# A change to a kernel

A Trainium2 kernel in raw Bass. Each change is traced through the code before it is run; then its result is given, and at the end why.

## The inputs

From the reference program:

~~~python
kernel_name = 'mk_flamingo_gated_d4_seqx_r8_6b1b33'
~~~

The reference program's inputs, by name, type and shape:

~~~text
x: float32 [4, 256, 256]
ctx_2048: float32 [4, 512, 256]
mask_BxS2_ik0: int32 [4, 512]
mask_BxS2_bk0: bool [4, 512]
g_xattn: float32 [4]
g_ffn: float32 [4]
L0_xattn_Wq: float32 [256, 256]
L0_xattn_bq: float32 [256]
L0_xattn_Wk: float32 [256, 256]
L0_xattn_bk: float32 [256]
L0_xattn_Wv: float32 [256, 256]
L0_xattn_bv: float32 [256]
L0_xattn_Wo: float32 [256, 256]
L0_xattn_bo: float32 [256]
L0_xattn_ln_gamma: float32 [256]
L0_xattn_ln_beta: float32 [256]
L0_xattn_residual_scale: float32 []
L0_ffn_gate_w: float32 [8, 256]
L0_ffn_w_gate: float32 [8, 256, 176]
L0_ffn_w_up: float32 [8, 256, 176]
L0_ffn_w_down: float32 [8, 176, 256]
L0_ffn_shgate_w: float32 [256]
L0_ffn_shw_gate: float32 [256, 352]
L0_ffn_shw_up: float32 [256, 352]
L0_ffn_shw_down: float32 [352, 256]
L1_ffn_router_w: float32 [256, 8]
L1_ffn_shared_gate: float32 [256, 256]
L1_ffn_shared_up: float32 [256, 256]
L1_ffn_shared_down: float32 [256, 256]
L1_ffn_w_gate: float32 [8, 256, 128]
L1_ffn_w_up: float32 [8, 256, 128]
L1_ffn_w_down: float32 [8, 128, 256]
L2_xattn_wq: float32 [256, 256]
L2_xattn_bq: float32 [256]
L2_xattn_wkv: float32 [512, 256]
L2_xattn_bkv: float32 [512]
L2_xattn_wp: float32 [256, 256]
L2_xattn_bp: float32 [256]
L2_ffn_up_weight: float32 [1024, 256]
L2_ffn_down_weight: float32 [256, 1024]
L2_ffn_up_scale: float32 [1024]
L2_ffn_down_scale: float32 [256]
L2_ffn_output_scale: float32 [1]
L3_xattn_context_lens: int32 [1]
L3_xattn_Wq: float32 [256, 256]
L3_xattn_bq: float32 [256]
L3_xattn_gq: float32 [256]
L3_xattn_Wk: float32 [256, 256]
L3_xattn_bk: float32 [256]
L3_xattn_gk: float32 [256]
L3_xattn_Wv: float32 [256, 256]
L3_xattn_bv: float32 [256]
L3_xattn_Wk_img: float32 [256, 256]
L3_xattn_bk_img: float32 [256]
L3_xattn_gk_img: float32 [256]
L3_xattn_Wv_img: float32 [256, 256]
L3_xattn_bv_img: float32 [256]
L3_xattn_Wo: float32 [256, 256]
L3_xattn_bo: float32 [256]
L3_ffn_gate_w: float32 [16, 256]
L3_ffn_w1: float32 [16, 352, 256]
L3_ffn_w2: float32 [16, 256, 176]
L3_ffn_shared_w1: float32 [704, 256]
L3_ffn_shared_w2: float32 [256, 352]
~~~

## The kernel

This version passes the check below. Parts that the changes do not touch are left out, as marked.

~~~python
from contextlib import ExitStack
import numpy as np
import concourse.bass as bass
from concourse import mybir
F32 = mybir.dt.float32
F32R = mybir.dt.float32r
I32 = mybir.dt.int32
U8 = mybir.dt.uint8
ACT = mybir.ActivationFunctionType
ALU = mybir.AluOpType
AX = mybir.AxisListType
P = 128
D = 256
KC = D // P
B = 4
S = 256
M = 512
T = B * S // P
QT = S // P
KT = M // P
NH = 16
HD = D // NH
NP = NH // 2
# ... lines 24 to 37 left out
TILES = [-(-u // P) for u in UNITS]
ROUTED = [0, 1, 3]
SHARED_FIRST = {0: False, 1: True, 3: False}
BG, BU, BD, BW = 0, D, 2 * D, 3 * D
# ... lines 42 to 44 left out
RAWS = 3
# ... lines 46 to 54 left out
FIRST_BUFFER = {0: 1, 2: 0, 3: 1}
# ... lines 56 to 59 left out
GATE_BANKS, UP_BANKS = (5, 6), (7, 4)
LATE_BANKS = (2, 3)
SPARE_BANKS = UP_BANKS
FIRST_SUMS, SECOND_SUMS = (0, 1), (2, 3)
LATE = {0: ("dt", "dd", "ot", "oe", "wo", "wd", "wr", "wn"), 2: ("dt", "dd", "ot", "oe", "wo", "wd", "wn"),
        3: ("dt", "dd", "ot", "oe", "wo", "wd")}
HOOKS = [{1: [("late", "dt", 0), ("late", "dd", 0)], 2: [("late", "dt", 1), ("late", "dd", 1)],
         3: [("late", "ot"), ("late", "oe")], 4: [("late", "wo")], 5: [("late", "wd")],
         6: [("late", "wr"), ("late", "wn"), ("statistics", 1)], 7: [("root", 1), ("normal", 1)],
         8: [("turn", 1), ("halves", 1)], 9: [("logits", 1), ("route", 1, 0), ("route", 1, 1)],
         10: [("route", 1, 2)], 11: [("weights", 1)], 12: [("combine", 1)], 15: [("add", 0)],
         16: [("mem", "scale"), ("extra", 0), ("extra", 1)], 17: [("mem", "round")],
         18: [("mem", "diag"), ("mem", "whole")], 19: [("mem", "spread")], 20: [("mem", "normal")],
         21: [("mem", "turn")], 22: [("mem", "context0"), ("mem", "spread1")],
         23: [("mem", "context1"), ("mem", "normal1")], 24: [("mem", "mask"), ("mem", "turn1")],
         25: [("mem", "kept")]},
         {-1: [("logits", 0), ("route", 0, 0), ("route", 0, 1), ("route", 0, 2)],
         0: [("weights", 0), ("combine", 0), ("extra", 0), ("statistics", 1), ("root", 1)], 1: [("normal", 1)],
         2: [("turn", 1), ("halves", 1)], 3: [("logits", 1)], 4: [("route", 1, 0)],
         5: [("route", 1, 1)], 6: [("route", 1, 2)], 7: [("weights", 1)], 9: [("combine", 1)],
# ... lines 80 to 87 stand in the diff
         6: [("statistics", 1)], 7: [("root", 1), ("normal", 1)], 8: [("turn", 1)], 9: [("halves", 1)],
         10: [("logits", 1)], 11: [("route", 1, 0)], 12: [("route", 1, 1)], 13: [("route", 1, 2)],
         14: [("weights", 1)], 16: [("combine", 1)], 26: [("add", 0)]}]
LEADS = {2: {9: [("au", 0), ("kt", 0, 0), ("kt", 0, 1), ("ke", 0, 0), ("ke", 0, 1), ("kw", 0)],
         12: [("ln", 0)], 13: [("lm", 0)], 14: [("xt", 0), ("xe", 0)],
         15: [("q", 0), ("kk", 0, 2), ("ln", 1)],
# ... lines 94 to 105 stand in the diff
HALVES = 2
JJ = NP // HALVES
HALF_UNITS = UNITS_OF_BATCH // HALVES
# ... lines 109 to 112 left out
RING_A = {0: (5,), 2: (2, 3, 5), 3: (2, 3)}
RING_B = {0: (3, 6, 7), 2: (6, 7), 3: (5, 6, 7)}
PREP = {
    0: [("kt", 0, -36.8), ("ke", 0, -28.6), ("kt", 1, -27.6), ("ke", 1, -27.3), ("kw", None, -27.2),
        ("ln", None, -32.8), ("lm", None, -29.4), ("xt", None, -27.4), ("xe", None, -26.8), ("q", None, -24),
        ("qe", None, -19.6), ("qw", None, -19.5), ("kr", 0, -15), ("qr", 0, -17.2), ("kr", 1, -12.4),
        ("qr", 1, -8.8), ("v", 0, -16), ("ve", 0, -15.7), ("v", 1, -11.6), ("ve", 1, -7.7)],
    2: [("kt", 0, -28.8), ("ke", 0, -28.6), ("kt", 1, -27.5), ("ke", 1, -27.4), ("kw", None, -25.4),
        ("ln", None, -43.4), ("lm", None, -36.3), ("xt", None, -33.6), ("xe", None, -31.2), ("q", None, -24.4),
        ("kk", 2, -24.4), ("tq", None, -21.2), ("qe", None, -20.6), ("qw", None, -17.6), ("kr", 0, -21),
        ("qr", 0, -4.8), ("kr", 1, 5.9), ("qr", 1, -1.9), ("v", 0, 7.6), ("ve", 0, 8.2), ("v", 1, 10.6),
        ("ve", 1, 10.6)],
    3: [("ln", None, -43.8), ("lm", None, -35), ("xt", None, -32.2), ("xe", None, -31.6), ("kp", 0, -31.4),
        ("sq", 0, -31.4), ("kk", 0, -28.6), ("tk", 0, -27.6), ("te", 0, -23.6), ("kp", 1, -28.4), ("sq", 1, -27),
        ("kk", 1, -25), ("tk", 1, -24), ("te", 1, -22.8), ("kw", None, -22.6), ("q", None, -25), ("sq", 2, -23.5),
        ("kk", 2, -21.4), ("tq", None, -19.2), ("qe", None, -18.6), ("qw", None, -17.2), ("kr", 0, -14.4),
# ... lines 129 to 137 stand in the diff
    2: [("dt", 0, 1.8), ("dd", 0, 2.4), ("dt", 1, 4.4), ("dd", 1, 4.4), ("ot", None, 13.3), ("oe", None, 13.8),
        ("wo", None, 17.4), ("wd", None, 18.2), ("wn", None, 20.2)],
    3: [("dt", (0, 0), 4.6), ("dd", (0, 0), 5.2), ("dt", (0, 1), 5.6), ("dd", (0, 1), 6.2), ("dt", (1, 0), 6.6),
# ... lines 141 to 144 left out
FOLLOW = {0: (17.6, 4.6, 10, 19), 2: (30.2, 9.2, 0, 0), 3: (25.6, 9.2, 16, 22)}
CHAINS = {
    0: ["kt0 kt1", "kt0 ke0 ke1 kw kr0 kr1", "kt1 ke1", "ln lm xt xe q qe qw qr0 qr1", "v0 v1", "v0 ve0 ve1", "v1 ve1",
# ... lines 148 to 154 stand in the diff
    place = {(st[0] + "".join(str(i) for i in st[2:]), st[1]): n for n, st in enumerate(steps) if len(st) > 1}
    for c in range(B):
        for chain in CHAINS[blk]:
            names = chain.split()
# ... lines 159 to 164 stand in the diff
    for c in range(B - 1):
        assert place["wd" if blk == 3 else "wn", c] < place["dd00", c + 1], (blk, c)
    asked = [st for st in steps if st[0] in ("ln", "ms") or (blk == 0 and st[0] == "wd")]
    taken = [("wd",) + st[1:] if st[0] == "wr" else st for st in steps if st[0] in ("ln", "ms", "wr")]
    assert asked == taken, blk
MISC = {"au": -20, "ng": 0.9, "nt": 2.1, "ne": 2.3, "nw": 2.4, "nr": 2.5, "cl": 1.4, "ev": 0.3, "fx": 3.5, "fw": 3, "fe": 1.2, "lg": 4.6, "ro1": 1.5, "ro2": 3.5, "ce": .8}
def order(blk):
# ... lines 172 to 175 left out
    led = [step for steps in LEADS.get(blk, {}).values() for step in steps]
    def at(pos, *step):
        if step in led:
            pos = -20000 + led.index(step)
        put.append((pos, len(put), step))
    for c in range(B):
        r = UNITS_OF_BATCH * c
        if c < 2:
# ... lines 184 to 191 stand in the diff
        if peak:
            for k in range(UNITS_OF_BATCH):
                at(r + k, "mx", c, k)
# ... lines 195 to 210 left out
        for name, arg, off in FINISH[blk]:
            if c == B - 1 and name in LATE[blk]:
                off = 10000 * (1 + LATE[blk].index("dt" if name == "dd" else name)) + off
            arg = () if arg is None else arg if isinstance(arg, tuple) else (arg, 0)
            at(done + off, name, c, *arg)
# ... lines 216 to 230 left out
FILLS_A = ("dt", "wo")
FILLS_B = ("xt", "kt", "q", "kp", "tk", "tq", "v", "nt", "ot")
HI_STEPS = {0: ("xe", "ke", "qe", "oe"), 2: ("ke", "qe"), 3: ("xe", "te", "qe", "oe")}
LO_STEPS = ("xe", "ke", "te", "qe", "oe")
FILLS_F = ("ft", "lg", "ct")
def emptied(blk, fill):
    name, b = (fill + (0,))[0:2]
    rest = fill[2:]
# ... lines 239 to 244 left out
    if name == "xt":
        return "lo_done", ("xe", b)
    if name == "kt":
        return "lo_done", ("ke", b) + rest
    if name == "tk":
        return "lo_done", ("te", b) + rest
    if name == "tq" or (name == "q" and blk == 0):
        return "lo_done", ("qe", b)
    if name == "q":
        return "kn_done", ("kk", b, 2)
    if name == "kp":
        return "kn_done", ("kk", b) + rest
    if name == "ot":
        return "lo_done", ("oe", b)
    if name == "v":
        return "v_done", ("ve", b) + rest
# ... lines 261 to 266 left out
    return "mx_done", fill
class Plan:
    def __init__(self, blk):
        self.blk, self.steps = blk, order(blk)
        check_order(blk, self.steps)
        raised = {"lo_done": LO_STEPS, "hi_done": HI_STEPS[blk], "kn_done": ("kk",), "v_done": ("ve",),
                  "nm_done": ("ne",), "dt_done": ("dd",), "wo_done": ("wd",), "mx_done": ("mx",),
                  "a_full": FILLS_A, "b_full": FILLS_B, "mx_full": ("mx",), "ss_done": ("sq",)}
# ... lines 275 to 283 left out
        led = LEADS.get(blk, {})
        self.lead = {n: some for n, some in led.items()}
        first = [st for some in led.values() for st in some]
        assert first == self.steps[:len(first)], blk
        self.steps = self.steps[len(first):len(self.steps) - len(self.late)]
        self.bank, self.before, self.left = {}, {}, {}
        turn = {}
        early = [st for n, some in led.items() if n < TILES[blk - 1] + 2 for st in some]
        self.lead_left = {}
        for st in first:
            if st[0] in FILLS_A + FILLS_B:
                ring = SPARE_BANKS if blk == 3 else SECOND_SUMS if st in early else FIRST_SUMS
                bank = self.bank[st] = ring[turn.get(ring, 0) % 2]
                turn[ring] = turn.get(ring, 0) + 1
                if bank in self.lead_left:
                    self.before[st] = self.lead_left[bank]
                elif ring != SPARE_BANKS:
                    self.before[st] = ("f_acc", 4) if ring == FIRST_SUMS else ("f_cth", 2)
                kind, by = emptied(blk, st)
                self.lead_left[bank] = kind, self.count[kind, by]
        turn = {}
        self.left.update(self.lead_left)
        self.score_before = {}
        for st in self.steps + self.late:
            if st[0] == "sc" and st[1] == 0 and st[2] < len(SCORE_BANKS[blk]) and SCORE_BANKS[blk][st[2]] in self.left:
                self.score_before[st] = self.left[SCORE_BANKS[blk][st[2]]]
            if st[0] in FILLS_A + ("mx",) + FILLS_B + FILLS_F:
                ring = RING_A[blk] if st[0] in FILLS_A + ("mx",) else RING_B[blk]
                if st[0] == "mx" and st[1] == 0 and st[2] < FIRST_MAXIMA[blk]:
                    ring = FIRST_SUMS + SECOND_SUMS
                if st in self.late:
                    ring = LATE_BANKS
                bank = self.bank[st] = ring[turn.get(ring, 0) % len(ring)]
                turn[ring] = turn.get(ring, 0) + 1
                if bank in self.left:
                    self.before[st] = self.left[bank]
                elif bank in SCORE_BANKS[blk] and st in self.late:
                    self.before[st] = ("p_exp", UNITS_OF_BATCH * B)
# ... lines 322 to 325 left out
        for st in [st for some in self.lead.values() for st in some] + self.steps + self.late:
# ... lines 327 to 331 left out
def flamingo(nc, a, out):
    first = -(-nc.sbuf_base // 64) * 64
    top = [0]
    def at(name, offset, shape, dt=F32):
        return nc.alloc_sbuf_tensor_at(name, shape, dt, offset=first + offset)
    def size(shape, dt=F32):
        return int(np.prod(shape[1:])) * (1 if dt == U8 else 4)
    def sb(name, shape, dt=F32):
        offset = top[0]
        top[0] += -(-size(shape, dt) // 32) * 32
        assert first + top[0] <= nc.sbuf_usable_end, name
# ... lines 343 to 351 left out
    kst = [at(f"keys{i}", KREG + i * 16384, [P, NP, M], F32R) for i in range(2)]
# ... lines 353 to 355 left out
    QREG = region(32768)
    qst = [at(f"queries{i}", QREG + i * 16384, [P, 2, NP, S], F32R) for i in range(2)]
# ... lines 358 to 361 left out
    PREG = region(24576)
    probs = at("probs", PREG, [P, 3, 2, 4, S])
    ff_raw = at("ff_raw", PREG, [P, RAWS, BW])
# ... lines 365 to 370 stand in the diff
    w_hi = sb("w_hi", [P, 6, KC, D], F32R)
    WL = region(12288)
    w_lo = at("w_lo", WL, [P, 6, KC, D], F32R)
# ... lines 374 to 378 left out
    qt_st = at("queries_turned", SREG + 8192, [P, 2, 2, S], F32R)
# ... lines 380 to 388 left out
    o_t = at("o_t", OREG, [P, G, 2 * S])
# ... lines 390 to 394 left out
    for i in range(2):
        k, q = KREG + 16384 * i, QREG + 16384 * i
        ff_tensors.append({
# ... lines 398 to 401 left out
            "wh0": at(f"ff_wh0{i}", k, [P, BW], F32R),
# ... lines 403 to 405 left out
            "first": [at(f"ff_first{i}{n}", q + 8192 + 4096 * n, [P, BW]) for n in range(2)] +
                     [at(f"ff_first{i}2", q + (4096, 1024)[i], [P, BW])]})
    ct_raw = [at(f"ct_raw{b}", (PREG, OREG)[b // 2] + b % 2 * 4096, [P, KC, M]) for b in range(B)]
    kn = sb("kn", [P, 2, D])
# ... lines 410 to 412 left out
    xt_hi = sb("xt_hi", [P, KC, S], F32R)
    xt_lo = sb("xt_lo", [P, KC, S], F32R)
    o_n = sb("o_n", [P, QT, D])
    ot_hi, ot_lo = xt_hi, xt_lo
    mt_hi = [xt_hi, at("mt_hi", SREG + 8192, [P, KC, S], F32R)]
    mt_lo = [xt_lo, at("mt_lo", SREG + 10240, [P, KC, S], F32R)]
# ... lines 419 to 424 left out
    ident_raw = at("ident_raw", PREG + 22528, [P, P])
# ... lines 426 to 434 left out
    ve = sb("ve", [P, T])
# ... lines 436 to 449 left out
    sems = {}
# ... lines 451 to 454 left out
    kd = nc.dram_tensor("keys_out", (B, 2, 2, HD, NP, M), F32, kind="Internal").ap()
    qd = nc.dram_tensor("queries_out", (B, 2, 3, HD, NP, S), F32, kind="Internal").ap()
# ... lines 457 to 470 left out
        if (kind, blk) not in counted:
            counted[kind, blk] = sum(attention_events(kind, g) for g in (0, 2, 3) if g < blk)
        return counted[kind, blk]
    ATTENTION_EVENTS = (
        "xn_done a_full b_full hi_done lo_done ss_done kn_done v_done nm_done dt_done wo_done "
        "st_full p_exp p_done mx_full mx_done o_full o_done neg_done on_done pw_in pw_out").split()
    FF_EVENTS = (
        "f_xn f_xt f_hi f_lo f_rt f_cb f_ct f_cth f_pin f_pout f_gf f_sd f_sw f_uf f_hm f_hh "
        "f_hr f_dd f_w1h f_w1r f_w2h f_w2r f_acc f_gh f_gl f_re f_ree").split()
    MEMORY_EVENTS = ("c_xn c_xt c_hi c_lo c_cnh c_cnl c_sf c_mx c_pn c_tf c_th c_tl c_pv c_x c_pin c_pout "
                     "c_mr q_int q_t q_tc q_diag q_sp q_sc").split()
# ... lines 482 to 488 stand in the diff
    for name in ATTENTION_EVENTS + FF_EVENTS + MEMORY_EVENTS + LOADS + START + CHAINS:
        sem(name)
    chain = {"dve": 0, "pool": 0}
# ... lines 492 to 501 left out
    def passes(eng, dst, lhs, rhs, start=True, stop=True, groups=KC):
# ... lines 503 to 508 left out
                n += 1
        return last
    zeroed = [0]
    def zero_stack(eng, stack):
# ... lines 513 to 518 stand in the diff
        return 16 * ({0: 2, 2: 4, 3: 8}[blk] - 2 * which)
    def attention(blk):
        peak = blk != 0
        two = blk == 3
# ... lines 523 to 556 left out
        def wait_bank(eng, st):
            if st in plan.before:
                kind, n = plan.before[st]
# ... lines 560 to 563 left out
        def bank(st):
            return psum[:, plan.bank[st], :]
        def wait_readers(eng, st, names):
            for kind, n in plan.readers(st, names).items():
                w(eng, kind, n)
        def buf(b):
            return (FIRST_BUFFER[blk] + b) % 2
# ... lines 571 to 573 left out
        def add_bias(eng, dst, mat, m=P, stop=True):
# ... lines 575 to 581 left out
                    lambda c: ctx_lo[:, c, b * M + lo_:b * M + hi_]]
        def key_bias(m):
            return bias_c[:, (0 if blk == 0 else 4) + m:(0 if blk == 0 else 4) + m + 1]
        def wait_loaded(eng, b, ph):
# ... lines 586 to 592 stand in the diff
                for mat, m in mats:
                    last = passes(eng, dst[0:m], mm_lhs(m), parts(mat), stop=(blk, mat) not in BIAS)
                    if (blk, mat) in BIAS:
                        last = add_bias(eng, dst[0:m], mat, m)
# ... lines 597 to 631 left out
            def xt(st):
# ... lines 633 to 635 left out
                for c in range(KC):
                    for qt in range(QT):
                        last = eng.transpose(bank(st)[:, c * S + qt * P:c * S + (qt + 1) * P],
                                             xn[:, qt, c * P:(c + 1) * P], ident)
                then(last, "b_full")
            def queries(st):
# ... lines 642 to 644 left out
                w(eng, "lo_done", plan.count["lo_done", ("xe", b)])
                wait_bank(eng, st)
                if blk == 0:
                    for m in range(2):
                        last = passes(eng, bank(st)[:, m * S:(m + 1) * S], parts(WQ, slice(m * P, (m + 1) * P)),
# ... lines 650 to 716 left out
            def maxima(st):
                _, b, k = st
                pair, m, qt = k // 4, k // 2 % 2, k % 2
                if b == 0 and k == 0 and FIRST_MAXIMA[blk]:
                    wait(eng, "f_acc", ACC_DONE[blk] - T // 2)
                if b == 0 and k == (2 if FIRST_MAXIMA[blk] else 0):
                    wait(eng, "f_acc", ACC_DONE[blk])
# ... lines 724 to 756 left out
            def do(st):
# ... lines 758 to 785 left out
                elif st[0] == "ft":
                    wait_bank(eng, st)
                    ff_parts[blk].turn(eng, 0, st[1], plan.bank[st])
# ... lines 789 to 795 left out
        def act(eng, between={}):
            def copy_hi(st, fill, dst, src=None):
                filled(eng, fill)
                then(eng.activation(dst, bank(fill) if src is None else src, ACT.Copy), "hi_done")
            def keys_hi(st):
                _, b, i = st
                if b and i == 0:
                    eng.wait_ge(sems["d_kw"], written(b - 1))
                if blk and b == 0 and i == 0:
                    ff_wait(eng, blk - 1, *(("f_xt", 2 * KC) if two else ("f_ct", 2)))
                if blk != 3:
                    fill = ("kt", b, i)
                    filled(eng, fill)
                    then(eng.activation(kt_st[:, i, 1, :], bank(fill), ACT.Identity, bias=key_bias(i)), "hi_done")
                else:
                    fill = ("tk", b, i)
                    copy_hi(st, fill, kt_st[:, :, 1, 2 * P * i:2 * P * (i + 1)],
                            bank(fill).rearrange("p (m c) -> p m c", m=2))
            def queries_hi(st):
                b = st[1]
                if b:
                    eng.wait_ge(sems["d_qw"], written(b - 1))
                elif blk == 2:
                    eng.wait_ge(sems["d_wm"], weights_written(1, 0))
                if blk:
                    copy_hi(st, ("tq", b), qt_st[:, :, 0, :], bank(("tq", b)).rearrange("p (m c) -> p m c", m=2))
                    return
                fill = ("q", b)
                filled(eng, fill)
                for m in range(2):
                    ins = eng.activation(qt_st[:, m, 0, :], bank(fill)[:, m * S:(m + 1) * S], ACT.Identity,
                                         bias=bias_c[:, 2 + m:3 + m])
                then(ins, "hi_done")
            def turned_hi(st, fill, dst):
                wait_readers(eng, st, ("q", "wo"))
                copy_hi(st, fill, dst[:, :, :].rearrange("p c t -> p (c t)"))
# ... lines 832 to 841 stand in the diff
                _, b, i = st
                fill = ("v", b, i)
                filled(eng, fill)
                if i == 0:
                    w(eng, "o_full", PARTS * (b - 1))
                def put(slot, kts, scale=1.0):
                    src = bank(fill)[:, kts[0] * D:(kts[-1] + 1) * D].rearrange("p (s h c) -> p s h c", c=HD, h=NH)
# ... lines 849 to 857 left out
            def maxima_turned(st):
                _, b, ph = st
                n = HALVES * (B * (layer - 1) + b) + ph
                if n:
                    eng.wait_ge(sems["d_nw"], 16 * n)
# ... lines 863 to 884 left out
            def evacuate(c, g):
# ... lines 886 to 890 left out
                wd = nparts * S
                then(eng.activation(o_t[:, g, 0:wd], psum[:, SUM_BANK, 0:wd], ACT.Copy), "o_done")
            def do(st):
                if st[0] in ("ke", "te"):
                    keys_hi(st)
                elif st[0] == "qe":
                    queries_hi(st)
                elif st[0] == "xe" and blk != 2:
                    turned_hi(st, ("xt", st[1]), xt_hi)
# ... lines 900 to 926 left out
        def pool_root(eng, n, src, dst, width, times=None):
# ... lines 928 to 933 left out
        def pool(eng, between={}):
# ... lines 935 to 947 left out
            def keys_in(b, ph):
                wait_buffer(b, ph)
                eng.wait_ge(sems["d_kw"], written(b))
                pairs = slice(JJ * ph, JJ * (ph + 1))
                for m in range(2):
                    src, r = kd[b, m, :, :, pairs, :].rearrange("s r j c -> (s r) j c"), 64 * m
                    move(kst[buf(b)][r:r + 2 * HD, pairs, :], src, f"d_r{buf(b)}{ph}")
                    move(kst[buf(b)][r + 2 * HD:r + AUG, pairs, :], src[HD:2 * HD], f"d_r{buf(b)}{ph}")
            def queries_in(b, ph):
                wait_buffer(b, ph)
                eng.wait_ge(sems["d_qw"], written(b))
                if blk and b == 0:
                    eng.wait_ge(sems["d_aq"], 16 * B)
                pairs = slice(JJ * ph, JJ * (ph + 1))
                slots = 3 if peak else 2
                for m in range(2):
                    src, r = qd[b, m, 0:slots, :, pairs, :].rearrange("s r j c -> (s r) j c"), 64 * m
                    move(qst[buf(b)][r:r + HD, m, pairs, :], src[0:HD], f"d_r{buf(b)}{ph}")
                    move(qst[buf(b)][r + HD:r + HD * (slots + 1), m, pairs, :], src, f"d_r{buf(b)}{ph}")
            def maxima_in(b, ph):
                eng.wait_ge(sems["d_nw"], 16 * (HALVES * (B * (layer - 1) + b) + ph + 1))
# ... lines 969 to 971 left out
                for m in range(2):
                    r = 64 * m + AUG
                    move(qst[buf(b)][r:r + n, m, pairs, :], turned[m], f"d_nr{ph}")
            n = 0
            def do(st):
                nonlocal n
                if st[0] == "au" and blk and st[1] == 1:
                    pass
                elif st[0] == "au" and (blk or st[1]):
                    if two and st[1] == 0:
                        attention_over(eng, 2, "st_full")
                        eng.wait_ge(sems["d_kept"], 16)
                    constant_rows(st[1])
                elif st[0] == "kr":
                    keys_in(st[1], st[2])
                elif st[0] == "qr":
# ... lines 988 to 994 left out
                elif st[0] == "ln":
                    pool_root(eng, n, ve[:, 0:QT], rstd[:, 0:QT], QT)
                    n += 1
                elif st[0] == "ms":
# ... lines 999 to 1002 left out
                elif st[0] == "wr":
                    pool_root(eng, n, ve[:, 2:2 + QT], rstd[:, 2:2 + QT], QT)
                    n += 1
                if st in between:
# ... lines 1007 to 1013 stand in the diff
            roots = [0]
            root_of = {}
            def dl(ins):
# ... lines 1017 to 1021 left out
            def quantize(src, slot):
# ... lines 1023 to 1027 left out
                for qt in range(QT):
                    ins = eng.tensor_scalar(src[:, qt, :], src[:, qt, :], small[:, slot + 2 + qt:slot + 3 + qt],
                                            MAGIC, ALU.mult, ALU.add)
                dl(ins)
                return eng.tensor_scalar(src[:, :, :], src[:, :, :], -MAGIC, 127.0, ALU.add, ALU.min)
# ... lines 1033 to 1036 left out
            def ln(st):
# ... lines 1038 to 1040 left out
                if blk:
                    ff_wait(eng, blk - 1, "f_acc", QT * (b + 1))
# ... lines 1043 to 1048 left out
                ask_root(eng.tensor_scalar(ve[:, 0:QT], mv[:, 0:QT, 1], LN_EPS, None, ALU.add), st)
            def lm(st):
                b = st[1]
                w(eng, "pw_out", root_of[("ln", b)])
                if b:
                    filled(eng, ("xt", b - 1))
# ... lines 1055 to 1061 left out
            def mean_square(st):
                _, b, i = st
                w(eng, "ss_done", plan.count["ss_done", ("sq", b, i)])
                pair = slice(2 * i, 2 * i + 2)
                ask_root(eng.tensor_scalar(rms[:, 1, pair], rms[:, 0, pair], 1.0 / D, RMS_EPS, ALU.mult, ALU.add),
                         st)
            def normal(st):
                _, b, i = st
                fill = ("q", b) if i == 2 else ("kp", b, i)
# ... lines 1071 to 1076 stand in the diff
                        if i:
                            eng.wait_ge(sems["d_rows3"], 32)
                    gains = ((R3_KI, R3_KI), (R3_MIX, R3_K), (R3_Q, R3_Q))[i]
                    for k in range(2):
                        ins = eng.scalar_tensor_tensor(kn[:, k, :], bank(fill)[:, k * D:(k + 1) * D],
                                                       rms[:, 2, 2 * i + k:2 * i + k + 1],
                                                       rows[:, gains[k], :], ALU.mult, ALU.mult)
                else:
                    wait_readers(eng, st, ("tq",))
                    filled(eng, fill)
                    sc = x_slot(b)
                    for k in range(2):
                        ins = eng.scalar_tensor_tensor(kn[:, k, :], bank(fill)[:, k * D:(k + 1) * D],
# ... lines 1090 to 1092 left out
                    ins = eng.tensor_tensor(kn[:, :, :], kn[:, :, :],
                                            rows[:, 0:1, :].to_broadcast([P, 2, D]), ALU.add)
# ... lines 1095 to 1097 left out
            def keys_lo(st):
                _, b, i = st
                w(eng, "hi_done", plan.count["hi_done", st])
                if blk != 3:
                    ins = eng.scalar_tensor_tensor(kt_st[:, i, 0, :], bank(("kt", b, i)), key_bias(i),
                                                   kt_st[:, i, 1, :].bitcast(F32), ALU.add, ALU.subtract)
                else:
                    cols = slice(2 * P * i, 2 * P * (i + 1))
                    ins = less(kt_st[:, :, 0, cols], bank(("tk", b, i)).rearrange("p (m c) -> p m c", m=2),
                               kt_st[:, :, 1, cols])
                then(ins, "lo_done")
            def queries_lo(st):
                b = st[1]
                w(eng, "hi_done", plan.count["hi_done", st])
                if blk:
                    ins = less(qt_st[:, :, 1, :], bank(("tq", b)).rearrange("p (m c) -> p m c", m=2),
                               qt_st[:, :, 0, :])
                else:
                    for m in range(2):
                        ins = eng.scalar_tensor_tensor(qt_st[:, m, 1, :], bank(("q", b))[:, m * S:(m + 1) * S],
                                                       bias_c[:, 2 + m:3 + m], qt_st[:, m, 0, :].bitcast(F32),
                                                       ALU.add, ALU.subtract)
                then(ins, "lo_done")
            def turned_lo(st, fill, hi, lo):
                flat = lambda t: t[:, :, :].rearrange("p c t -> p (c t)")
                if blk == 2:
                    wait_readers(eng, st, ("q", "wo"))
                    filled(eng, fill)
                    ins = eng.tensor_scalar(flat(hi), bank(fill), -127.0, None, ALU.max)
                else:
                    w(eng, "hi_done", plan.count["hi_done", st])
                    ins = less(flat(lo), bank(fill), flat(hi))
# ... lines 1130 to 1182 left out
            def finish(st):
                b = st[1]
                fill = ("wo", b)
# ... lines 1186 to 1240 left out
            def do(st):
# ... lines 1242 to 1247 left out
                elif st[0] == "fx":
                    eng.wait_ge(sems["d_kw"], written(B - 1))
                    ff_parts[blk].normalize(eng, 0)
                elif st[0] == "fe":
                    if st[1] == 0:
                        w(eng, "st_full", UNITS_OF_BATCH * (B - 1))
                    if st[1] == 0 and blk != 2:
                        eng.wait_ge(sems["d_qw"], written(B - 1))
# ... lines 1256 to 1286 left out
        def sp(eng, first_weights, between={}):
# ... lines 1288 to 1343 left out
    class Part:
# ... lines 1345 to 1355 left out
        def statistics(self, eng, h, taken=False):
# ... lines 1357 to 1372 left out
        def turn(self, eng, h, c, bank):
# ... lines 1374 to 1464 left out
    def feed_forward(f):
# ... lines 1466 to 1477 left out
        at = {n: list(names) for n, names in HOOKS[f].items()}
        for n, some in LEADS.get(f + 1, {}).items():
            assert n <= N - 2 and (n >= tiles + 1 or all(st[0] != "ln" for st in some))
# ... lines 1481 to 1506 left out
        def pe(eng, heads=None, lead=None):
# ... lines 1508 to 1579 left out
        def loaded(eng, n):
            eng.wait_ge(sems[f"d_fu{n % RAWS}"], landings(n))
        def loaded_down(eng, n):
            eng.wait_ge(sems[f"d_fd{n % RAWS}"], landings(n))
        def act(eng, heads=None, lead=None, only_first=False):
# ... lines 1585 to 1660 left out
        def pool(eng, heads=None, lead=None, extra=None):
# ... lines 1662 to 1691 left out
        def dve(eng, heads=None, lead=None):
# ... lines 1693 to 1718 left out
            def add(e, h, some=range(4)):
# ... lines 1720 to 1759 left out
        def load_tile(eng, n):
            slot = n % RAWS
            for name, free, (c0, c1) in zip("ud", ("f_w1h", "f_w2h") if sign else ("f_w1r", "f_w2r"), pieces):
                if n >= FIRST + RAWS:
                    w(eng, free, n - RAWS + 1)
                elif n >= FIRST:
                    if f != 1:
                        attention_over(eng, f, "o_full")
                    if n >= RAWS:
                        eng.wait_ge(sems[f"d_f{name}{slot}"], landings(n - RAWS))
# ... lines 1770 to 1774 left out
        def weights_out(eng, h):
# ... lines 1776 to 1781 left out
            eng.dma_start(runs[e0:e1, :].rearrange("(e g) c -> e g c", g=each),
                          src.to_broadcast([spec["E"], each, HALF])).then_inc(sems["d_wm"], 16)
            s0, s1 = (0, e0) if e0 else (e1, ends)
            src = combine[h][spec["E"]:spec["E"] + 1, :].rearrange("e (one c) -> e one c", one=1)
            eng.dma_start(runs[s0:s1, :].rearrange("(one g) c -> one g c", one=1),
                          src.to_broadcast([1, s1 - s0, HALF])).then_inc(sems["d_wm"], 16)
        ones = 2 if SHARED_FIRST.get(f) else 0
        def load_weights(eng, n):
            slot, h = n % WEIGHTS, half_of(n)
            w(eng, "f_sw", n - WEIGHTS + 1)
            if n % tiles < ones:
                eng.dma_start(ff_w[slot][:, :], a["one"].to_broadcast([P, HALF])).then_inc(sems[f"d_fw{slot}"], 16)
# ... lines 1794 to 1797 left out
            eng.dma_start(ff_w[slot][:, :], src.to_broadcast([RUNS, RUN, HALF])).then_inc(sems[f"d_fw{slot}"], 16)
# ... lines 1799 to 1821 left out
    def memory_pe(eng):
# ... lines 1823 to 1861 left out
        def ahead(name):
            if name == "diag":
                ff_wait(eng, 0, "f_acc", 4)
# ... lines 1865 to 1883 left out
        def main():
            eng.wait_ge(sems["f_acc"], T)
# ... lines 1886 to 2092 left out
    def _(eng):
# ... lines 2094 to 2161 left out
        eng.wait_ge(sems["f_acc"], T)
# ... lines 2163 to 2188 left out
        loads_and_sends(ff[2], 10, 2 * TILES[2] - 1, heads3, SENDS[3])
# ... lines 2190 to 2193 left out
        ff[3][5](eng, FIRST, FIRST + RAWS)
        ff[3][4](eng, 2, 2 * TILES[3] - 1)
        out_rows = out.rearrange("(t p) n -> t p n", p=P)
        for t in range(T):
            eng.wait_ge(sems["f_acc"], 3 * T + t + 1)
            load(out_rows[t], x[:, t, :], "d_out")
        eng.wait_ge(sems["d_out"], 16 * T)
    @block.gpsimd
    def _(eng):
        eng.memset(half_neg[:, :], -0.5)
        zero_stack(eng, qst[1])
        zero_stack(eng, kst[1])
        def start():
            eng.wait_ge(sems["xn_done"], 1)
            then(eng.memset(bias_raw[:, :, :], 0.0), "z_done")
            for dst, src in ((mask_i[:, :], a["mask_keys"]), (lens_i[:, :], a["lens"].to_broadcast([P, 1])),
                             (g_all[:, :], a["gates"].to_broadcast([P, 8])),
                             (scal[:, 0:1], a["residual_scale"].to_broadcast([P, 1])),
                             (scal[:, 1:2], a["output_scale"].to_broadcast([P, 1]))):
                eng.dma_start(dst, src).then_inc(sems["d_small"], 16)
            link(eng, "pool", eng.memset(values[:, :, :, :], 0.0))
            for buf in range(2):
                one = values[:, buf, 0:4, 0:NH * VW].rearrange("p s (h c) -> p s h c", c=VW)[:, :, :, HD]
                eng.memset(one, 1.0)
            eng.wait_ge(sems["d_ident"], 48)
            for buf in range(2):
                mixed = values[:, buf, 4, 0:NH * VW].rearrange("p (h c) -> p h c", c=VW)[:, :, HD]
                ins = eng.tensor_copy(mixed, not_img[:, 2:3].to_broadcast([P, NH]))
            then(ins, "v_init")
            eng.wait_ge(sems["v_init"], 1)
        heads0, heads2, heads3 = attend[0][2](eng, {("ln", 0): start}), attend[2][2](eng), attend[3][2](eng)
        heads0.main()
        def split(m, done):
            link(eng, "pool", eng.tensor_copy(w_hi[:, m], w_raw[:, m]))
            then(eng.tensor_tensor(w_lo[:, m], w_raw[:, m], w_hi[:, m].bitcast(F32), ALU.subtract), done)
        def weights2(i):
            eng.wait_ge(sems["d_w2"], 32)
            split((WK, WV)[i], "w2_l")
        def weights3(mats):
            for m in mats:
                eng.wait_ge(sems[f"d_w3{m}"], 16)
                split(m, "w3_l")
        ahead, memory = memory_pool(eng)
        ff[0][2](eng, heads0, ahead, weights2)
# ... lines 2238 to 2244 stand in the diff
        ff[2][2](eng, heads2, heads3, lambda i: weights3(((WQ,), (WO,))[i]))
        heads3.main()
        ff[3][2](eng, heads3)
    @block.scalar
    def _(eng):
# ... lines 2250 to 2272 left out
        heads0 = attend[0][1](eng, {("qe", 0): values_matrix, ("sc", 0, 3): others, ("sc", 0, 7): last,
# ... lines 2274 to 2286 left out
    def _(eng):
# ... lines 2288 to 2290 left out
        then(eng.memset(qst[0][:, :].bitcast(F32), 0.0), "s_zeroed")
# ... lines 2292 to 2363 left out
def kernel(**inputs):
# ... lines 2365 to 2383 left out
    turned = np.array([(2 * j + m) * HD + r for m in range(2) for r in range(HD) for j in range(NP)])
    arrays = {}
    arrays["x"] = v["x"].reshape(B * S, D)
    arrays["ctx"] = v["ctx_2048"].reshape(B * M, D)
    arrays["ctx_t"] = chunks(arrays["ctx"].T)
    arrays["w0"] = np.stack([chunks(v["L0_xattn_Wq"].T[:, turned]), chunks(v["L0_xattn_Wk"].T[:, turned]),
                             chunks(v["L0_xattn_Wv"].T), chunks(v["L0_xattn_Wo"].T)], 1)
    wkv, bkv = v["L2_xattn_wkv"], v["L2_xattn_bkv"]
    arrays["w2"] = np.stack([chunks(wkv[0:D].T[:, turned]), chunks(wkv[D:2 * D].T)], 1)
    arrays["w2_nat"] = np.stack([chunks(v["L2_xattn_wq"][turned]), chunks(v["L2_xattn_wp"])], 1)
    arrays["w3"] = np.stack([chunks(v["L3_xattn_Wq"][:, turned]), chunks(v["L3_xattn_Wk"][:, turned]),
                             chunks(v["L3_xattn_Wv"]), chunks(v["L3_xattn_Wo"]),
                             chunks(v["L3_xattn_Wk_img"][:, turned]), chunks(v["L3_xattn_Wv_img"])], 1)
    arrays["biases"] = np.stack([
        np.stack([v["L0_xattn_bv"], v["L0_xattn_bo"], bkv[D:2 * D], v["L3_xattn_bv"], v["L3_xattn_bo"]]),
        np.stack([v["L3_xattn_bq"][turned], v["L3_xattn_bk"][turned], v["L3_xattn_bk_img"][turned],
                  v["L3_xattn_bv_img"], np.zeros(D, np.float32)])])
    arrays["bias_cols"] = np.concatenate([m[turned].reshape(2, P).T for m in (
        v["L0_xattn_bk"], v["L0_xattn_bq"], bkv[0:D])], 1)
    key = np.arange(M).reshape(KT, P).T
    image = (key < IMG).astype(np.float32)
    aug_k = np.zeros((3, HD, M), np.float32)
# ... lines 2406 to 2409 left out
    arrays["aug_k"] = aug_k
    arrays["aug_q"] = np.pad(np.ones((1, NP * S), np.float32), ((HD - 1, 0), (0, 0)))
    arrays["ident"] = np.eye(P, dtype=np.float32)
    arrays["consts"] = np.concatenate([
        image, 1 - image], 1)
    arrays["text_at"] = np.where(key < IMG, -2.0 ** 30, key - IMG).astype(np.float32).T
    arrays["mask_keys"] = v["mask_BxS2_ik0"].reshape(B * KT, P).T
    arrays["mask_row"] = v["mask_BxS2_bk0"].reshape(1, B, M)
    arrays["lens"] = v["L3_xattn_context_lens"].reshape(1, 1)
    arrays["gates"] = np.concatenate([v["g_xattn"], v["g_ffn"]]).reshape(1, 8)
    arrays["residual_scale"] = v["L0_xattn_residual_scale"].reshape(1, 1)
    arrays["output_scale"] = v["L2_ffn_output_scale"].reshape(1, 1)
    for name in ("L0_xattn_ln_gamma", "L0_xattn_ln_beta", "L2_xattn_bp", "L2_ffn_down_scale"):
        arrays[name] = v[name]
    for name in ("L2_xattn_bq", "L3_xattn_gq", "L3_xattn_gk", "L3_xattn_gk_img"):
        arrays[name] = v[name][turned]
    gate0 = np.concatenate([v["L0_ffn_gate_w"].T, v["L0_ffn_shgate_w"][:, None]], 1)
    for f, m in ((0, gate0), (1, v["L1_ffn_router_w"]), (3, v["L3_ffn_gate_w"].T)):
        arrays[f"gate{f}"] = chunks(np.pad(m, ((0, 0), (0, 16 - m.shape[1]))))
    arrays["ff0"] = tiles_of(
        0, np.concatenate([units(v["L0_ffn_w_gate"]), v["L0_ffn_shw_gate"]], 1),
        np.concatenate([units(v["L0_ffn_w_up"]), v["L0_ffn_shw_up"]], 1),
        np.concatenate([v["L0_ffn_w_down"].reshape(-1, D), v["L0_ffn_shw_down"]], 0))
    arrays["ff1"] = tiles_of(
# ... lines 2434 to 2439 stand in the diff
    arrays["ff3"] = tiles_of(
        3, np.concatenate([units(w1[:, :, 0:H3]), sw1[:, 0:HS3]], 1),
        np.concatenate([units(w1[:, :, H3:]), sw1[:, HS3:]], 1),
        np.concatenate([v["L3_ffn_w2"].transpose(0, 2, 1).reshape(-1, D), v["L3_ffn_shared_w2"].T], 0))
    up, down = v["L2_ffn_up_weight"].T, v["L2_ffn_down_weight"].T
    arrays["ff2"] = np.concatenate([
# ... lines 2446 to 2449 left out
    for name, value in arrays.items():
# ... lines 2451 to 2454 left out
    out = nc.dram_tensor("out", (B * S, D), F32, kind="ExternalOutput").ap()
    flamingo(nc, aps, out)
    r = run_bass_kernel_spmd(nc, [given], core_ids=[0])
    return r.results[0]["out"].reshape(B, S, D)
~~~

## The check

Each version is built for the chip and then run in the instruction-level simulator with its race detector on. The run must end, and the outputs must be finite and agree with the reference within bounds. A version can fail by a data race, a semaphore race, a deadlock, NaN or inf, wrong values, a read of memory that it has not written, or a refusal by the build. The simulator fills memory that was never written with NaN and refuses most reads of bytes that still belong to an earlier tile.

## Change 1, to the kernel above

~~~diff
--- before.py
+++ after.py
@@ -80,8 +80,7 @@
          11: [("add", 0)]},
          {0: [("late", "dt")], 1: [("late", "dd")], 2: [("late", "ot"), ("late", "oe")],
          3: [("late", "wo"), ("late", "wd")], 4: [("late", "wn")], 5: [("statistics", 1), ("root", 1)], 6: [("normal", 1)],
-         7: [("turn", 1), ("halves", 1)], 9: [("add", 0, (0, 1))], 10: [("extra", 0)], 12: [("add", 0, (2, 3))],
-         13: [("extra", 1)]},
+         7: [("turn", 1), ("halves", 1)], 8: [("extra", 0)], 9: [("add", 0, (0, 1))], 13: [("add", 0, (2, 3)), ("extra", 1)]},
          {1: [("late", "dt", 0), ("late", "dd", 0), ("late", "dt", 1), ("late", "dd", 1)],
          2: [("late", "dt", 2), ("late", "dd", 2), ("late", "dt", 3), ("late", "dd", 3)],
          3: [("late", "ot"), ("late", "oe")], 4: [("late", "wo")], 5: [("late", "wd")],
@@ -94,12 +93,12 @@
          16: [("kr", 0, 0), ("tq", 0), ("qe", 0), ("qw", 0), ("kt", 1, 0), ("ke", 1, 0), ("lm", 1)],
          17: [("kr", 0, 1), ("kt", 1, 1), ("ke", 1, 1), ("xt", 1), ("xe", 1)],
          18: [("q", 1), ("kk", 1, 2)]},
-         3: {1: [("kp", 0, 0), ("sq", 0, 0), ("ms", 0, 0)], 5: [("kk", 0, 0)], 6: [("tk", 0, 0)],
-         7: [("kp", 0, 1), ("sq", 0, 1), ("ms", 0, 1)], 8: [("te", 0, 0), ("kk", 0, 1)],
-         9: [("tk", 0, 1), ("ln", 0), ("te", 0, 1), ("au", 0), ("kw", 0)], 10: [("lm", 0)], 11: [("xt", 0), ("xe", 0)],
-         12: [("q", 0), ("sq", 0, 2), ("ms", 0, 2)], 13: [("kk", 0, 2), ("tq", 0), ("qe", 0), ("qw", 0)],
-         14: [("ln", 1)]}}
-SENDS = {2: [("kw", 14), ("qw", 18)], 3: [("kw", 10), ("qw", 13)]}
+         3: {2: [("au", 0)], 7: [("kp", 0, 0), ("sq", 0, 0)], 8: [("ms", 0, 0)],
+         9: [("kp", 0, 1), ("sq", 0, 1), ("ln", 0), ("kk", 0, 0)],
+         10: [("tk", 0, 0), ("lm", 0), ("ms", 0, 1), ("te", 0, 0)], 11: [("xt", 0), ("xe", 0), ("kk", 0, 1)],
+         12: [("q", 0), ("tk", 0, 1), ("sq", 0, 2), ("ms", 0, 2), ("te", 0, 1), ("kw", 0)],
+         13: [("kk", 0, 2), ("tq", 0), ("qe", 0), ("qw", 0)], 14: [("ln", 1)]}}
+SENDS = {2: [("kw", 14), ("qw", 18)], 3: [("kw", 12), ("qw", 13)]}
 MEMORY_HOOKS = {5: [("clear",), ("statistics", 0)], 6: [("normal", 0)], 7: [("turn", 0), ("halves", 0)]}
 UNITS_OF_BATCH = 2 * NH
 PARTS = 2 * G
@@ -129,9 +128,10 @@
         ("qr", 0, -13.4), ("kr", 1, 7.5), ("qr", 1, -1.5), ("v", 0, 19.5), ("ve", 0, 20.1), ("v", 1, 22.5),
         ("ve", 1, 28.1)],
 }
-FIRST_SHIFT = {0: -16.4, 2: -14, 3: -2.5}
+FIRST_SHIFT = {0: -16.4, 2: -14, 3: 0.8}
 FIRST_MAXIMA = {2: 0, 3: 24}
-FIRST_VALUES = {3: (-1.6, -1.4)}
+FIRST_PLACES = {3: {("v", 0): -1.6, ("ve", 0): -1.6, ("v", 1): -1.4, ("ve", 1): -1.4, ("kr", 0): -9, ("qr", 0): -8,
+                    ("kr", 1): -7, ("qr", 1): -6}}
 FINISH = {
     0: [("dt", 0, 0), ("dd", 0, 0.6), ("dt", 1, 2.6), ("dd", 1, 2.6), ("ot", None, 5.1), ("oe", None, 5.7),
         ("wo", None, 7.6), ("wd", None, 8), ("wr", None, 8.1), ("wn", None, 11)],
@@ -148,7 +148,7 @@
         "dt00 dd00 dt10 dd10 ot oe wo wd wr wn"],
     2: ["kt0 kt1", "kt0 ke0 ke1 kw kr0 kr1", "kt1 ke1", "ln lm xt xe q kk2 tq qe qw qr0 qr1", "v0 v1", "v0 ve0 ve1",
         "v1 ve1", "dt00 dd00 dt10 dd10 ot oe wo wd wn"],
-    3: ["ln lm xt xe q sq2", "kp0 kp1 sq1", "kp0 sq0 kk0 tk0 te0 te1 kw kr0 kr1", "tk0 sq1 kk1 tk1 te1", "tk1 sq2 kk2 tq qe",
+    3: ["ln lm xt xe q sq2", "kp0 kp1 sq1", "kp0 sq0 kk0 tk0 te0 te1 kw kr0 kr1", "tk0 kk1 tk1 te1", "sq1 kk1", "tk1 kk2 tq qe", "sq2 kk2",
         "qe qw qr0 qr1", "v0 v1", "v0 ve0 ve1", "v1 ve1", "dt00 dd00 dt01 dd01 dt10 dd10 dt11 dd11 ot oe wo wd"]}
 IN_TURN = "kt0 kp0 xt q lm v0 xe sq0 ke0 te0 qe kw qw".split()
 def check_order(blk, steps):
@@ -159,6 +159,8 @@
             for one, two in zip(names, names[1:]):
                 assert place[one, c] < place[two, c], (blk, c, one, two)
     for name, c in place:
+        if blk == 3 and c and name in ("sq1", "sq2"):
+            assert place[("tk0", "tk1")[name == "sq2"], c] < place[name, c], (blk, c, name)
         if name in IN_TURN and c + 1 < B:
             assert place[name, c] < place[name, c + 1], (blk, c, name)
     assert place["wd" if blk == 3 else "wn", 1] < steps.index(("fs",)), blk
@@ -184,8 +186,8 @@
             at(MISC["au"] if c else -40, "au", c)
         for name, arg, off in PREP[blk]:
             early_ = off + (FIRST_SHIFT[blk] if c == 1 else 0)
-            if c == 0 and name in ("v", "ve") and blk in FIRST_VALUES:
-                early_ = FIRST_VALUES[blk][arg]
+            if c == 0:
+                early_ = FIRST_PLACES.get(blk, {}).get((name, arg), early_)
             at(r + early_, name, c, *(() if arg is None else (arg,)))
             if name == "sq":
                 at(r + early_ + .6, "ms", c, arg)
@@ -365,6 +367,7 @@
     ff_wh = at("ff_wh", PREG + RAWS * BW * 4, [P, 2, BW], F32R)
     ff_wl = at("ff_wl", PREG + (RAWS + 2) * BW * 4, [P, 2, 3 * D], F32R)
     ff_w2 = at("ff_w2", PREG + (RAWS + 4) * BW * 4, [P, HALF])
+    squares_first = at("squares_first", PREG + (RAWS + 2) * BW * 4, [P, 6, D])
     pn = at("pn", KREG + 24576, [P, 2, M])
     pt_lo = at("pt_lo", KREG + 8192, [P, 2, KT, P], F32R)
     bias_raw = at("bias_raw", PREG + 16384, [P, NB, D])
@@ -482,7 +485,7 @@
     LOADS = ([f"d_x{b}" for b in range(B)] + [f"d_ct{b}" for b in range(B)] + [f"d_w0{m}" for m in range(4)] +
              [f"d_w3{m}" for m in range(6)] +
              ("d_small d_ident d_bias d_w2 d_w2n d_rows0 d_rows2 d_rows3 d_rows3a d_gate d_mask1 d_down d_fu0 d_fu1 d_fu2 d_fd0 d_fd1 d_fd2 d_fw0 d_fw1 d_fw2 d_wm "
-              "d_cn0 d_cn1 d_out d_kw d_qw d_nw d_r00 d_r01 d_r10 d_r11 d_nr0 d_nr1 d_kept d_aq d_au0 d_au1").split())
+              "d_cn0 d_cn1 d_out d_kw d_qw d_nw d_r00 d_r01 d_r10 d_r11 d_nr0 d_nr1 d_kept d_aq d_au0 d_au1 d_zero0 d_zero1").split())
     START = ("v_init ct_l0 ones_done beta_used bp_used z_done g_tanh ct_h ct_l w0_h w0_l bias_h bias_l w2_l "
              "w3_l aug_done q_zeroed s_zeroed").split()
     CHAINS = ["dve", "pool"]
@@ -513,6 +516,11 @@
         then(eng.memset(stack[:, :].bitcast(F32), 0.0), "q_zeroed")
         zeroed[0] += 1
         eng.wait_ge(sems["q_zeroed"], zeroed[0])
+    def clear_other_heads(eng, i):
+        for m in range(2):
+            r = 64 * (1 - m)
+            eng.dma_start(qst[i][r:r + 64, m, :, :].rearrange("p j c -> p (j c)"),
+                          a["zeros"].to_broadcast([64, NP * S])).then_inc(sems[f"d_zero{i}"], 16)
     def landed(blk, b):
         return 16 * 8 * (B // 2 * (0, 2, 3).index(blk) + b // 2 + 1)
     def constants(blk, which):
@@ -586,7 +594,10 @@
             eng.wait_ge(sems[f"d_r{buf(b)}{ph}"], landed(blk, b))
             if b < 2:
                 wait(eng, f"d_au{buf(b)}", constants(blk, buf(b)))
-                eng.wait_ge(sems["q_zeroed"], {0: 2, 2: 3 + b, 3: 4 + min(b, 1)}[blk])
+                if blk:
+                    eng.wait_ge(sems[f"d_zero{buf(b)}"], 16 * 2 * (1 + (blk == 3 and b == 1)))
+                else:
+                    eng.wait_ge(sems["q_zeroed"], 2)
                 eng.wait_ge(sems["s_zeroed"], 1)
         def pe(eng):
             def project(mats, dst, mm_lhs):
@@ -832,10 +843,11 @@
             def squares(st):
                 _, b, i = st
                 fill = ("q", b) if i == 2 else ("kp", b, i)
-                wait_readers(eng, st, ("tk", "tq"))
+                if b:
+                    wait_readers(eng, st, ("tk", "tq"))
                 filled(eng, fill)
                 for k in range(2):
-                    ins = eng.activation(kn[:, k, :], bank(fill)[:, k * D:(k + 1) * D], ACT.Square,
+                    ins = eng.activation(kn[:, k, :] if b else squares_first[:, 2 * i + k, :], bank(fill)[:, k * D:(k + 1) * D], ACT.Square,
                                          accum_out=rms[:, 0, 2 * i + k:2 * i + k + 1])
                 then(ins, "ss_done")
             def values_of(st):
@@ -1007,7 +1019,7 @@
                     between[st]()
             def clear_second():
                 wait(eng, "f_acc", ACC_DONE[blk])
-                zero_stack(eng, qst[buf(1)])
+                clear_other_heads(eng, buf(1))
                 constant_rows(1)
             return Run(do)
         def dve(eng, between={}):
@@ -1071,6 +1083,8 @@
                 if blk == 2 and b == 0:
                     eng.wait_ge(sems["d_rows2"], 32)
                 if two:
+                    if b == 0:
+                        wait_readers(eng, st, ("tk", "tq"))
                     w(eng, "pw_out", root_of[("ms", b, i)])
                     if b == 0:
                         eng.wait_ge(sems["d_rows3a"], 48)
@@ -2238,7 +2252,7 @@
         memory()
         def queries_cleared(_):
             eng.wait_ge(sems["c_pv"], T)
-            zero_stack(eng, qst[FIRST_BUFFER[2]])
+            clear_other_heads(eng, FIRST_BUFFER[2])
         ff[1][2](eng, None, heads2, queries_cleared)
         heads2.main()
         weights3((WK, WKI, WV, WVI))
@@ -2434,6 +2448,7 @@
         1, np.concatenate([v["L1_ffn_shared_gate"], units(v["L1_ffn_w_gate"])], 1),
         np.concatenate([v["L1_ffn_shared_up"], units(v["L1_ffn_w_up"])], 1),
         np.concatenate([v["L1_ffn_shared_down"], v["L1_ffn_w_down"].reshape(-1, D)], 0))
+    arrays["zeros"] = np.zeros((1, NP * S), np.float32)
     arrays["one"] = np.ones((1, HALF), np.float32)
     H3, HS3 = FFN[3]["H"], FFN[3]["HS"]
     w1, sw1 = v["L3_ffn_w1"].transpose(0, 2, 1), v["L3_ffn_shared_w1"].T
~~~

### Trace

**Step 1. The hunks in order.**
- `HOOKS[2]`: `extra 0` moves from 10 to 8; `add (2,3)` moves from 12 to 13, beside `extra 1`.
- `LEADS[3]`: block 3's early steps are reordered (`kp`, `sq`, `ms`, `kk`, `tk`, `te`, `xt`, `xe`, `q`, `kw`). `SENDS[3]`: `kw` from 10 to 12.
- `FIRST_SHIFT[3]` becomes 0.8; `FIRST_PLACES` replaces `FIRST_VALUES` and also places `kr`/`qr` of batch 0.
- `CHAINS[3]` is split, and `check_order` gains an assert for `sq1`/`sq2` with c > 0.
- `squares_first`, [P, 6, D], at PREG + 5·BW·4.
- Semaphores `d_zero0`, `d_zero1`; `clear_other_heads` (two DMAs of zeros into `qst[i]`).
- `wait_loaded` waits on `d_zero*` in blocks 2 and 3.
- `squares` writes `squares_first` for b = 0; the `wait_readers` moves to `normal`.
- `clear_second` and `queries_cleared` call the DMA clear; a `zeros` array is added.

**Step 2. Hooks.** `ln` on the vector queue waits `f_acc` for `QT * (b + 1)`: 2 for b = 0 and 4 for b = 1. `add (0,1)` stays at 9 beside `ln 0`; `add (2,3)` at 13 precedes `ln 1` at 14. `extra 0` splits WQ at 8, before `q 0` at 12. `add` still comes early enough.

**Step 3. Order asserts for c = 0.** The flattened lead is au, kp00, sq00, ms00, kp01, sq01, ln0, kk00, tk00, lm0, ms01, te00, xt0, xe0, kk01, q0, tk01, sq02, ms02, te01, kw0, kk02, tq0, qe0, qw0, ln1. `kp0 sq0 kk0 tk0 te0 te1 kw` holds; `tk0 kk1 tk1 te1` holds; `sq1 kk1`, `sq2 kk2` and `tk1 kk2 tq qe` hold; `ln lm xt xe q sq2` holds. For c > 0, tk0 at -27.6 precedes sq1 at -27, and tk1 at -24 precedes sq2 at -23.5. These printed asserts let the list through, but none of them relates `xt` to `kk1`.

**Step 4. Banks of the lead fills.** The plan says `ring = SPARE_BANKS if blk == 3` and `SPARE_BANKS = UP_BANKS` = (7, 4), with `ring[turn.get(ring, 0) % 2]`. Walking `first`:
- kp00: turn 0, bank 7, no `before`. Its emptying is `kn_done` of kk00, count 1.
- kp01: turn 1, bank 4, no `before`. Its emptying is `kn_done` of kk01, count 2.
- tk00: turn 2, bank 7, `before` = `kn_done` ≥ 1.
- xt0: turn 3, bank 4, `before` = `kn_done` ≥ 2.
- q0: turn 4, bank 7, `before` = `lo_done` of te00.
- tk01: turn 5, bank 4, `before` = `lo_done` of xe0.
- tq0: turn 6, bank 7, `before` = `kn_done` of kk02.

The old order gave kp00 7, tk00 4, kp01 7, tk01 4, xt0 7. There xt0 waited for kk01, which stood at 8, well before xt0 at 11. Now kk01 stands after both `xt` and `xe` in the entry of 11.

**Step 5. Can xt0 start?** `emptied(3, ("kp", 0, 1))` meets the line `if name == "kp": return "kn_done", ("kk", b) + rest`, so the wait needs kk01. That increment comes from `normal` on the vector engine. The vector queue's order is te00, xe0, kk01. Its `xe0` is `turned_lo`, which for blk 3 takes the `else` branch: `w(eng, "hi_done", plan.count["hi_done", st])`. The increment for that count comes from `turned_hi` on the scalar engine, through `copy_hi`, which begins with `filled(eng, fill)` for `("xt", 0)`. That is met by `then(last, "b_full")` at the end of `xt` on the tensor engine.

The cycle is: tensor xt0 waits for vector kk01; vector kk01 stands behind vector xe0; vector xe0 waits for scalar xe0; scalar xe0 waits for tensor xt0.

**Step 6. Can anything break the cycle?** Could `kn_done` reach 2 otherwise? It is raised only by `kk` steps; kk00 gives 1, and kk02 stands later still, at 13. Could the vector engine pass over xe0? The Trainium skill page on TensorE calls ACT and DVE strict FIFO, and the blocking wait precedes kk01 in the stream. The line in `xt` that calls `wait_bank`, and the loop that walks the lead, are left out. `queries` and `ft` do print `wait_bank(eng, st)`, and `before` has its only printed use there. `Plan` also asserts that `self.steps` begins with the flat lead. If `xt` skipped the wait, its transposes would write bank 4 while kp01 was still to be read by kk01.

**Step 7. The clears.** For m = 0, rows 64..127 are zeroed; for m = 1, rows 0..63. In blocks 2 and 3 `slots` = 3, so `queries_in` fills r..r+15 and r+16..r+63, all remaining rows of each half. No uncleared row is left to be read. `d_zero0` gets 32 for block 2 and reaches 64 after block 3's `clear_second`; `d_zero1` gets 32. The formula asks 32 for block 2, 32 for block 3 b = 0 (buffer 1), and 64 for b = 1 (buffer 0). These match, and each is the full sum of its DMAs, as the skill's DMA page demands. An fp32 source into a float32r destination is a cast, which that page allows from GpSimd, the issuer here.

**Step 8. squares_first.** Slots 2i + k reach 5 of 6; size 6144 bytes, exactly `ff_wl`'s range. Whether ff 2 uses `ff_wl` while the lead runs is in lines left out. The `kn` reader wait moved to `normal` for b = 0, so kk01 waits for tk00 before rewriting `kn`.

**Step 9. Weighing.** The clears add up. The bank rotation puts xt0 behind kk01 while the vector stream puts kk01 behind xe0, which needs xt0. This holds on every schedule and does not depend on timing. The forecast is a hang in ff 2's lead for block 3; the remaining doubt is over the unprinted opening lines of `xt` and the unprinted lead walker.

Verdict before the run: it deadlocks (chance of passing: 14 in 100).

### Result

The version deadlocked.

~~~text
DeadlockException: Deadlock detected!
simulate(): machine quiescent with 19 timeline(s) still parked — deadlock:
  Core 0: DVE waits for ACT, ACT waits for PE, PE waits for DVE.
  Core 0: DVE is stuck at I-6543 (TensorTensor, kernel.py:1111): hi_done (Sem103) is 33 
~~~

## Trying a fix

Step 5's cycle is the fault. Before block 3, `hi_done` gets 5·4 + 3·4 = 32; `te00` makes it 33 and `xe0` would make 34. The vector queue is therefore past `te00` and parked at `xe0`. Line 1111 is left out, likely the helper `less`. Moving `kk01` before `xt0` supplies the missing `kn_done`.

~~~diff
--- before.py
+++ after.py
@@ -96,5 +96,5 @@
          3: {2: [("au", 0)], 7: [("kp", 0, 0), ("sq", 0, 0)], 8: [("ms", 0, 0)],
          9: [("kp", 0, 1), ("sq", 0, 1), ("ln", 0), ("kk", 0, 0)],
-         10: [("tk", 0, 0), ("lm", 0), ("ms", 0, 1), ("te", 0, 0)], 11: [("xt", 0), ("xe", 0), ("kk", 0, 1)],
+         10: [("tk", 0, 0), ("lm", 0), ("ms", 0, 1), ("te", 0, 0)], 11: [("kk", 0, 1), ("xt", 0), ("xe", 0)],
          12: [("q", 0), ("tk", 0, 1), ("sq", 0, 2), ("ms", 0, 2), ("te", 0, 1), ("kw", 0)],
          13: [("kk", 0, 2), ("tq", 0), ("qe", 0), ("qw", 0)], 14: [("ln", 1)]}}
~~~

`kk01` now needs only `tk00` and the root of `ms01`, both in the entry of 10, so `kn_done` arrives before `xe0` blocks the vector queue. No fill order, bank or count changes. The later waits, `q0` on `te00`, `tk01` on `xe0` and `tq0` on `kk02`, all point backwards. The remaining risk is a fault hidden behind the hang, in the reuse of `squares_first` or in the DMA clears of block 3. Chance of passing: 85 in 100.

The patched version passed the check.

The run confirms that the cycle is gone, with every bank kept; no chip ran the patched version. The patch cures the fault and gives up only the place of `xe0` ahead of `kk01`. By the printed waits, the end of entry 10 might also serve as a place for `kk01`, but it was not run, and the lines that walk the lead are left out. The forecast's "needs only" is false: `normal` also waits for `d_rows3a` and `d_rows3`. Naming `less` was a guess. No run tested the clears or `squares_first` alone.

## Why change 1 failed

A fill that takes over a bank must find its emptying step ahead, on that step's in-order engine, of everything that needs the fill. The same holds, each on its own engine, for the steps that the emptying step waits for. The rule follows from `self.before[st] = self.lead_left[bank]` and the blocking waits, with the Trainium skill's TensorE page on the strict FIFO queues of DVE and ACT. Before the change, `kk01` stood at 8, ahead of `xe0` at 11 on the vector queue; that order, not the distance, protected the handover. A chip would hang too (not run).

The trace in hindsight. Steps 4 and 5 decided it, and both hold. The recount of banks, waits, `d_zero` totals (32, 32, 64) and the 6144 bytes agrees. Step 6 rested on the left-out opening of `xt` and the left-out lead walker; the message does not name the instruction at which PE is stuck, but the reported cycle, and the pass once only `kk01` had moved, bear out that `xt` waits for its bank. The unseen use of `ff_wl` beside `squares_first` in step 8 stayed open; the patched version leaves those lines alone and passed with them.

To carry over. When steps that share rotating PSUM banks are reordered, rebuild the bank sequence and check that each fill's wait is met by a step that stands, on its in-order engine, ahead of everything needing that fill. Order asserts that cover only data chains miss the edges made by bank reuse.
